# A change to a kernel

A Trainium2 kernel in raw Bass. Each change is traced through the code before it is run; then its result is given, and at the end why.

## The inputs

The reference program's inputs, by name, type and shape:

~~~text
L0_attn_x: float32 [4, 1024, 128]
L0_attn_w_down_q: float32 [64, 128]
L0_attn_w_down_kv: float32 [64, 128]
L0_attn_w_up_q: float32 [1024, 64]
L0_attn_w_up_k: float32 [1024, 64]
L0_attn_w_up_v: float32 [1024, 64]
L0_attn_w_out: float32 [128, 1024]
L0_attn_ln_scale: float32 [128]
L0_attn_ln_bias: float32 [128]
L0_ffn_router_kernel_DE: float32 [128, 8]
L0_ffn_kernel_gating_EDF: float32 [8, 128, 256]
L0_ffn_kernel_up_EDF: float32 [8, 128, 256]
L0_ffn_kernel_down_EFD: float32 [8, 256, 128]
~~~

## The kernel

This version passes the check below. Parts that the changes do not touch are left out, as marked.

~~~python
from contextlib import ExitStack
from itertools import count
import numpy as np
import concourse.bass as bass
from concourse import mybir
F32 = mybir.dt.float32
F32R = mybir.dt.float32r
F16 = mybir.dt.float16
BF16 = mybir.dt.bfloat16
U32 = mybir.dt.uint32
ALU = mybir.AluOpType
ACT = mybir.ActivationFunctionType
AX = mybir.AxisListType.X
P = 128
B, S, D = 4, 1024, 128
H, DH = 16, 64
E, F = 8, 256
LN_EPS = 1e-5
ROPE_BASE = 10000.0
SCALE = 1.0 / 8.0
TILES = S // P
HALF = 512
CHUNKS = S // HALF
PAIRS = H // 2
STEPS = 16
FT = F // P
VW = 130
VLO = VW - DH
WBLOCKS = 5
LAST = PAIRS * B - 1
EXPERT_UNITS = CHUNKS * E
TURNS = EXPERT_UNITS * FT
ROUTE_TURNS = (22, 24, 25, 26, 27, 28, 29, 30)
SPLIT_LAG = 2
DOWN_LAG = 4
HALF_TILES = HALF // P
ROUTE = 17
FEED = ([("proj", a, c, swap) for a in range(2) for c in range(CHUNKS) for swap in range(2)]
        + [("value", 0, c, 0) for c in range(CHUNKS)]
        + [("max", 0, t, c) for t in range(TILES) for c in range(CHUNKS)]
        + [("max", 1, t, c) for t in range(2) for c in range(CHUNKS)] + [("turn", 0, 0, 0)]
        + [("max", 1, t, c) for t in range(2, TILES) for c in range(CHUNKS)] + [("turn", 1, 0, 0)])
NFEED = len(FEED)
LAST_MAX = [("max", a, TILES - 1, CHUNKS - 1) for a in range(2)]
FEED_AT = {job: n for n, job in enumerate(FEED)}
ATTN = [("attn", 0, c, 0) for c in range(CHUNKS)]
OUT = [("out", 0, c, 0) for c in range(CHUNKS)]
FEED_IN = {0: FEED[0:3], 1: FEED[3:6], 2: FEED[6:8], 3: FEED[8:10], 4: FEED[10:12], 5: FEED[12:16], 6: FEED[16:18],
           7: FEED[18:22], 8: FEED[22:24], 9: FEED[24:27], 10: FEED[27:30], 11: FEED[30:33], 12: FEED[33:36],
           13: FEED[36:39], 14: FEED[39:43], 15: FEED[43:44]}
FINISH_IN = {6: ATTN, 8: OUT}
SCORE_BANKS, JOB_BANKS = 3, 3
KEY_TILES = 2 * STEPS
WEIGHTS_STEP, WOUT_STEP = 4, 12
POOL_STEPS = (4, 6, 7, 8, 10, 11, 12, 14)
DVE_STEPS = tuple(s for s in range(STEPS) if s not in POOL_STEPS)
LAG = 2
def jobs_in(step, feeds, finishes):
    return (FINISH_IN.get(step, []) if finishes else []) + (FEED_IN.get(step, []) if feeds else [])
IN_ORDER = [job for step in range(STEPS) for job in jobs_in(step, True, True)]
BANK_OF = {job: n % JOB_BANKS for n, job in enumerate(IN_ORDER)}
def low_parts_done(step):
    own = POOL_STEPS if step % STEPS in POOL_STEPS else DVE_STEPS
    return own is POOL_STEPS, len(own) * (step // STEPS) + own.index(step % STEPS) + 1
def program(nc, x, w_pairs, w_out, w_down, ln_scale, ln_bias, router, w_gate, w_up, w_dn,
            rope_cos, rope_sin, identity, expert_rows, expert_ids, out):
    with ExitStack() as ctx:
        def sb(name, shape, dt=F32, where=ctx):
            return where.enter_context(nc.sbuf_tensor(name, shape, dt))
        def sem(name):
            return ctx.enter_context(nc.semaphore(name))
        psum = ctx.enter_context(nc.psum_tensor("psum", [P, 8, HALF], F32))
        score_ps = [psum[:, i] for i in range(SCORE_BANKS)]
        bank = [psum[:, SCORE_BANKS + i] for i in range(JOB_BANKS)]
        outacc = psum[:, 6:8]
        latent_ps = [psum[:, 2 * i:2 * i + 2] for i in range(2)]
        turn_ps = psum[:, 4:6]
        gate_ps = [psum[:, i] for i in range(2)]
        up_ps = [psum[:, 2 + i] for i in range(2)]
        wrow_ps = psum[:, 4]
        down_ps = psum[:, 5]
        side_ps = [psum[:, 6 + i] for i in range(2)]
        def flat(t):
            return t.rearrange("p a n -> p (a n)")
        ident = sb("ident", [P, P])
        eps = sb("eps", [P, 1])
        spare = sb("spare", [P, 16])
        raw_two = sb("raw_two", [P, 2 * E * F])
        x_front = raw_two[:].rearrange("p (t d) -> p t d", d=D)
        oacc = sb("oacc", [D, B, S])
        moments_x = sb("moments_x", [P, B * TILES, 2])
        rstd_x = sb("rstd_x", [P, B * TILES])
        stats = sb("stats", [P, TILES, 6])
        moments = sb("moments", [P, TILES, 2])
        sdev = sb("sdev", [P, TILES])
        rstd = sb("rstd", [P, TILES])
        with ExitStack() as phase:
            def sb1(name, shape, dt=F32):
                return sb(name, shape, dt, phase)
            cos_sb = sb1("cos_sb", [P, S])
            sin_sb = sb1("sin_sb", [P, S])
            scale_sb = sb1("scale_sb", [P, 1])
            bias_sb = sb1("bias_sb", [P, 1])
            wd_sb = sb1("wd_sb", [D, 4 * DH])
            c_both = [[sb1(f"c_both{i}{b}", [P, S], F32R) for b in range(B)] for i in range(2)]
            w_raw = sb1("w_raw", [P, WBLOCKS, P])
            w_hi = sb1("w_hi", [P, WBLOCKS, P], F32R)
            w_lo = sb1("w_lo", [P, WBLOCKS, P], F32R)
            wo_raw = sb1("wo_raw", [P, D])
            wo_hi = sb1("wo_hi", [P, D], F32R)
            wo_lo = sb1("wo_lo", [P, D], F32R)
            vsl = [sb1(f"vsl{i}", [P, TILES, 2, VW], F16) for i in range(2)]
            t_sin = [sb1(f"t_sin{i}", [P, HALF]) for i in range(2)]
            rot = [sb1(f"rot{i}", [P, S]) for i in range(2)]
            qk_hi = [sb1(f"qk_hi{i}", [P, S], F32R) for i in range(2)]
            q_both = [[sb1(f"q_both{i}{h}", [P, S], F32R) for h in range(2)] for i in range(2)]
            k_twice = [[sb1(f"k_twice{i}{h}", [P, S], F32R) for h in range(2)] for i in range(2)]
            q_max = [sb1(f"q_max{h}", [DH + 2, S], F32R) for h in range(2)]
            k_ones = [sb1(f"k_ones{h}", [DH + 2, S], F32R) for h in range(2)]
            row_max = [sb1(f"row_max{h}", [P, CHUNKS, TILES]) for h in range(2)]
            max_all = [sb1(f"max_all{h}", [P, TILES]) for h in range(2)]
            max_parts = [sb1(f"max_parts{h}", [P, 2 * TILES], F32R) for h in range(2)]
            max_turned = [sb1(f"max_turned{h}", [2 * TILES, P], F32R) for h in range(2)]
            probs = [sb1(f"probs{i}", [P, 2, HALF]) for i in range(4)]
            probs_lo = [sb1(f"probs_lo{i}", [P, 2, HALF], F16) for i in range(4)]
            o_sb = [sb1(f"o_sb{i}", [P, 2, 2, VW]) for i in range(2)]
            o_sum = [sb1(f"o_sum{i}", [P, 4, DH]) for i in range(2)]
            o_rden = [sb1(f"o_rden{i}", [P, 4]) for i in range(2)]
            attn = sb1("attn", [P, TILES, P])
            o_part = [sb1(f"o_part{c}", [D, HALF]) for c in range(CHUNKS)]
            aT_hi = sb1("aT_hi", [P, S], F32R)
            aT_lo = sb1("aT_lo", [P, S], F32R)
            n_front = probs[0][:].rearrange("p a (t d) -> p (a t) d", d=D)
            hT = rot[0]
            var_y = sb1("var_y", [P, TILES])
            rstd_y = sb1("rstd_y", [P, TILES])
            sdev_y = sb1("sdev_y", [P, TILES])
        router_sb = sb("router_sb", [D, E])
        ids_sb = sb("ids_sb", [P, TILES, E])
        rows_in = sb("rows_in", [2 * E, E * P])
        rows_r = sb("rows_r", [2 * E, E * P], F32R)
        x_all = sb("x_all", [P, B * TILES, D])
        raw_down = sb("raw_down", [P, E * FT * D])
        stage = [raw_two[:, 0:E * F], raw_two[:, E * F:2 * E * F], raw_down[:]]
        wg_hi = sb("wg_hi", [D, E * F], F32R)
        wg_lo = sb("wg_lo", [D, E * F], F32R)
        wu_hi = sb("wu_hi", [D, E * F], F32R)
        wu_lo = sb("wu_lo", [D, E * F], F32R)
        wn_hi = sb("wn_hi", [P, E * FT * D], F32R)
        wn_lo = sb("wn_lo", [P, E * FT * D], F32R)
        ln_st = [sb(f"ln_st{k}", [P, TILES, 6]) for k in range(3)]
        ln_mv = [sb(f"ln_mv{k}", [P, TILES, 2]) for k in range(3)]
        ln_dev = [sb(f"ln_dev{k}", [P, TILES]) for k in range(3)]
        ln_inv = [sb(f"ln_inv{k}", [P, TILES]) for k in range(3)]
        out_shift = sb("out_shift", [P, TILES])
        o_now = sb("o_now", [D, S])
        y_sb = sb("y_sb", [P, TILES, D])
        res_sb = sb("res_sb", [P, TILES, D])
        n1_sb = sb("n1_sb", [P, TILES, D])
        z_sb = sb("z_sb", [P, TILES, D])
        moe_sb = sb("moe_sb", [P, TILES, D])
        nf_sb = sb("nf_sb", [P, TILES, D])
        zT = sb("zT", [D, S])
        zT_hi = sb("zT_hi", [D, S], F32R)
        zT_lo = sb("zT_lo", [D, S], F32R)
        lg = sb("lg", [P, TILES, E])
        lmax = sb("lmax", [P, TILES])
        lexp = sb("lexp", [P, TILES, E])
        lsum = sb("lsum", [P, TILES])
        lrec = sb("lrec", [P, TILES])
        pr = sb("pr", [P, TILES, E])
        top = sb("top", [P, TILES, 8])
        top_at = sb("top_at", [P, TILES, 8], U32)
        top_f = sb("top_f", [P, TILES, 8])
        gap = sb("gap", [P, TILES])
        egap = sb("egap", [P, TILES])
        eden = sb("eden", [P, TILES])
        w_1 = sb("w_1", [P, TILES])
        w_2 = sb("w_2", [P, TILES])
        hot_1 = sb("hot_1", [P, TILES, E])
        hot_2 = sb("hot_2", [P, TILES, E])
        hot_w1 = sb("hot_w1", [P, TILES, E])
        hot_w2 = sb("hot_w2", [P, TILES, E])
        wfull = sb("wfull", [P, TILES, E])
        w_high = sb("w_high", [P, TILES, E], F32R)
        w_both = sb("w_both", [P, TILES, 2 * E])
        wT = sb("wT", [2 * E, S], F32R)
        act_sb = [sb(f"act_sb{i}", [P, HALF]) for i in range(2)]
        wrow_sb = [sb(f"wrow_sb{i}", [P, HALF]) for i in range(2)]
        actw_sb = [sb(f"actw_sb{i}", [P, HALF]) for i in range(2)]
        fuse = [sb(f"fuse{i}", [P, HALF]) for i in range(4)]
        f_hi = [sb(f"f_hi{i}", [P, HALF], F32R) for i in range(4)]
        f_lo = [sb(f"f_lo{i}", [P, HALF], F32R) for i in range(4)]
        dT = sb("dT", [D, HALF])
        consts_in, fills_done, x_in = sem("consts_in"), sem("fills_done"), sem("x_in")
        x_first, x_rest = sem("x_first"), sem("x_rest")
        ln_stats, ln_moments, ln_sdev, ln_rstd = sem("ln_stats"), sem("ln_moments"), sem("ln_sdev"), sem("ln_rstd")
        ln_steps, y_sdev, ln_y_inverse, n_ready = sem("ln_steps"), sem("y_sdev"), sem("ln_y_inverse"), sem("n_ready")
        n_turned, h_done = sem("n_turned"), sem("h_done")
        c_ready, c_hi_done, c_lo_done = sem("c_ready"), sem("c_hi_done"), sem("c_lo_done")
        raw_in, w_hi_done, w_done, v_hi_done = sem("raw_in"), sem("w_hi_done"), sem("w_done"), sem("v_hi_done")
        wo_in, wo_hi_done, wo_done = sem("wo_in"), sem("wo_hi_done"), sem("wo_done")
        aux_ready, aux_taken = sem("aux_ready"), sem("aux_taken")
        out_ready, attn_taken, aT_hi_done = sem("out_ready"), sem("attn_taken"), sem("aT_hi_done")
        out_copied, out_added = sem("out_copied"), sem("out_added")
        rope_sum, qk_hi_done, qk_lo_done = sem("rope_sum"), sem("qk_hi_done"), sem("qk_lo_done")
        both_in = [sem("both_in0"), sem("both_in1")]
        score_in = [sem("score_in0"), sem("score_in1")]
        max_whole = sem("max_whole")
        max_hi, max_split = sem("max_hi"), sem("max_split")
        rows_put = [sem("rows_put0"), sem("rows_put1")]
        scores_ready, probs_done = sem("scores_ready"), sem("probs_done")
        lo_dve, lo_pool = sem("lo_dve"), sem("lo_pool")
        pv_done, o_copied, o_recip, o_added, o_done = (
            sem("pv_done"), sem("o_copied"), sem("o_recip"), sem("o_added"), sem("o_done"))
        o_moved, o_turned, y_done, res_done, x1_done = (
            sem("o_moved"), sem("o_turned"), sem("y_done"), sem("res_done"), sem("x1_done"))
        econsts_in, rows_done = sem("econsts_in"), sem("rows_done")
        stage_in = [sem(f"stage_in{i}") for i in range(3)]
        stage_hi, stage_lo = sem("stage_hi"), sem("stage_lo")
        st_done, mv_done, dev_done, inv_done = (
            [sem(f"{name}{k}") for k in range(3)] for name in ("st_done", "mv_done", "dev_done", "inv_done"))
        n1_done, z_done, nf_done = sem("n1_done"), sem("z_done"), sem("nf_done")
        z_turned, z_copied, z_hi_done, z_lo_done = sem("z_turned"), sem("z_copied"), sem("z_hi_done"), sem("z_lo_done")
        logits_ready, route_dve, route_act = sem("logits_ready"), sem("route_dve"), sem("route_act")
        w_turned, wT_done = sem("w_turned"), sem("wT_done")
        gate_ready, wrow_ready, up_ready, down_done = (
            sem("gate_ready"), sem("wrow_ready"), sem("up_ready"), sem("down_done"))
        act_done, wrow_done, actw_done = sem("act_done"), sem("wrow_done"), sem("actw_done")
        fuse_done, f_hi_done, f_lo_done = sem("fuse_done"), sem("f_hi_done"), sem("f_lo_done")
        dT_done, d_turned, d_taken, result_done, stored = (
            sem("dT_done"), sem("d_turned"), sem("d_taken"), sem("result_done"), sem("stored"))
        experts = [(w_gate, wg_hi, wg_lo), (w_up, wu_hi, wu_lo), (w_dn, wn_hi, wn_lo)]
        first_consts = ((ident, identity), (cos_sb, rope_cos), (sin_sb, rope_sin), (scale_sb, ln_scale),
                        (bias_sb, ln_bias), (wd_sb, w_down))
        expert_consts = ((router_sb, router), (ids_sb, expert_ids), (rows_in, expert_rows))
        block = ctx.enter_context(nc.Block())
        def batch_of(t, b):
            return t[:, bass.ds(b * TILES, TILES), :]
        def in_dram(t, b):
            return t[bass.ds(b, 1)].rearrange("b (t p) d -> p (b t) d", p=P)
        @block.sync
        def _(sp):
            for dst, src in first_consts:
                sp.dma_start(dst[:], src).then_inc(consts_in, 16)
            for b in range(B):
                sp.dma_start(batch_of(x_front, b), in_dram(x, b)).then_inc(x_in, 16)
            def load_weights(pair):
                sp.dma_start(w_raw[:], w_pairs[bass.ds(pair, 1)].rearrange("a p c n -> p (a c) n")).then_inc(raw_in, 16)
                sp.dma_start(wo_raw[:], w_out[bass.ds(pair, 1)].rearrange("a p n -> (a p) n")).then_inc(wo_in, 16)
            load_weights(0)
            def put(dst, src, h, signal):
                sp.dma_start(dst.bitcast(F32), src[h * DH:(h + 1) * DH, :].bitcast(F32)).then_inc(signal, 16)
            def feed(n, par, first):
                sp.wait_ge(qk_hi_done, 2 * n + 2)
                for h in range(2):
                    put(q_both[par][h][0:DH, :], qk_hi[0], h, both_in[h])
                    put(k_twice[par][h][0:DH, :], qk_hi[1], h, both_in[h])
                    put(k_twice[par][h][DH:P, :], qk_hi[1], h, both_in[h])
                    if h == 0:
                        sp.wait_ge(qk_lo_done, 2 * n + 1)
                    put(q_both[par][h][DH:P, :], rot[0], h, both_in[h])
                sp.wait_ge(qk_lo_done, 2 * n + 2)
                for h in range(2):
                    if not first:
                        sp.wait_ge(scores_ready, n * KEY_TILES - (KEY_TILES // 2) * (1 - h))
                    put(q_max[h][0:DH, :], qk_hi[0], h, score_in[h])
                    put(k_ones[h][0:DH, :], rot[1], h, score_in[h])
                    sp.wait_ge(aux_taken, n * NFEED + (FEED_AT[("turn", h, 0, 0)] + 1))
                    for part in range(2):
                        sp.dma_start(q_max[h][DH + part:DH + part + 1, :].bitcast(F32),
                                     max_turned[h][part * TILES:(part + 1) * TILES, :].bitcast(F32)).then_inc(rows_put[h], 16)
            feed(0, 0, True)
            feed(1, 1, False)
            sp.wait_ge(n_ready, B)
            for n in range(2):
                sp.dma_start(stage[n], experts[n][0]).then_inc(stage_in[n], 16)
            with sp.Fori(0, PAIRS - 1) as pair:
                sp.wait_ge(w_done, pair + 1)
                sp.wait_ge(wo_done, pair + 1)
                load_weights(pair + 1)
                for k in range(2, B + 2):
                    feed(pair * B + k, k % 2, False)
            for n in range(PAIRS * B - B + 2, PAIRS * B):
                feed(n, n % 2, False)
            sp.wait_ge(out_added, 2 * PAIRS * B)
            sp.dma_start(batch_of(x_all, 0), in_dram(x, 0)).then_inc(x_first, 16)
            for dst, src in expert_consts:
                sp.dma_start(dst[:], src).then_inc(econsts_in, 16)
            sp.dma_start(stage[2], experts[2][0]).then_inc(stage_in[2], 16)
            for b in range(1, B):
                sp.dma_start(batch_of(x_all, b), in_dram(x, b)).then_inc(x_rest, 16)
            with sp.Fori(0, B) as b:
                sp.wait_ge(result_done, b + 1)
                sp.dma_start(in_dram(out, b), batch_of(x_all, b)).then_inc(stored, 16)
            sp.wait_ge(stored, 16 * B)
        @block.tensor
        def _(pe):
            def free(n, m, before):
                if before in ATTN:
                    pe.wait_ge(attn_taken, 2 * m + (ATTN.index(before) + 1))
                elif before in OUT:
                    pe.wait_ge(out_copied, 2 * m + (OUT.index(before) + 1))
                elif before is not None:
                    pe.wait_ge(aux_taken, n * NFEED + (FEED_AT[before] + 1))
            def feed_job(n, b, bank, which):
                kind, a, t, c = which
                if kind == "proj":
                    for w in (w_hi, w_lo):
                        mm = pe.matmul(bank, w[:, 2 * a + c, :], c_both[a][b][:, t * HALF:(t + 1) * HALF],
                                       start=w is w_hi, stop=w is w_lo)
                elif kind == "value":
                    for i in range(HALF // P):
                        for w in (w_hi, w_lo):
                            k0 = t * HALF + i * P
                            mm = pe.matmul(bank[:, i * P:(i + 1) * P], c_both[1][b][:, k0:k0 + P], w[:, 4, :],
                                           start=w is w_hi, stop=w is w_lo)
                elif kind == "max":
                    if which == ("max", 0, 0, 0):
                        pe.wait_ge(qk_hi_done, 2 * n + 2)
                    rows = slice(a * DH, (a + 1) * DH)
                    mm = pe.matmul(bank, qk_hi[0][rows, t * P:(t + 1) * P], qk_hi[1][rows, c * HALF:(c + 1) * HALF],
                                   start=True, stop=True)
                else:
                    pe.wait_ge(max_split, 2 * n + (a + 1))
                    mm = pe.transpose(bank[0:2 * TILES, 0:P], max_parts[a][:].bitcast(F32), ident[:])
                mm.then_inc(aux_ready, 1)
            def turn_attention(m, bank, c):
                pe.wait_ge(o_done, m * 4 + (3 + c))
                for t in range(HALF // P):
                    mm = pe.transpose(bank[:, t * P:(t + 1) * P], attn[:, c * (HALF // P) + t, :], ident[:])
                mm.then_inc(out_ready, 1)
            def project_out(m, bank, c):
                pe.wait_ge(attn_taken, 2 * m + (c + 1))
                for k, (w, a) in enumerate(((wo_hi, aT_hi), (wo_lo, aT_hi), (wo_hi, aT_lo))):
                    mm = pe.matmul(bank, w[:], a[:, c * HALF:(c + 1) * HALF], start=k == 0, stop=k == 2)
                mm.then_inc(out_ready, 1)
            def score(g, par, s, i, first):
                h, qh, kp = s // 8, s % 8 // 4, s % 4
                tile = 2 * s + i
                at = tile % SCORE_BANKS
                if tile >= SCORE_BANKS:
                    pe.wait_ge(probs_done, g * KEY_TILES + (tile - SCORE_BANKS + 1))
                elif not first:
                    pe.wait_ge(probs_done, g * KEY_TILES - ((KEY_TILES - 1 - at) % SCORE_BANKS))
                if i == 0 and s % 8 == 0:
                    pe.wait_ge(both_in[h], 64 * g + 64)
                    pe.wait_ge(score_in[h], 32 * g + 32)
                    pe.wait_ge(rows_put[h], 32 * g + 32)
                k0 = (2 * kp + i) * P
                pe.matmul(score_ps[at], k_twice[par][h][:, k0:k0 + P],
                          q_both[par][h][:, qh * HALF:(qh + 1) * HALF], start=True, stop=False)
                mm = pe.matmul(score_ps[at], k_ones[h][:, k0:k0 + P],
                               q_max[h][:, qh * HALF:(qh + 1) * HALF], start=False, stop=True)
                mm.then_inc(scores_ready, 1)
            def values(g, par, s, i, first):
                t = s % STEPS
                h, kp = t // 8, t % 4
                pool, count = low_parts_done(s)
                if i == 0:
                    if s == 0:
                        pe.wait_ge(aux_taken, g * NFEED + (FEED_AT[("value", 0, 1, 0)] + 1))
                    if kp == 0 and not (first and s == 0):
                        pe.wait_ge(o_copied, g * 4 + s // 4)
                    pe.wait_ge(lo_pool if pool else lo_dve, g * len(POOL_STEPS if pool else DVE_STEPS) + count)
                high = probs[t % 4][:, i, :].bitcast(BF16).rearrange("p (n two) -> p n two", two=2)
                v = vsl[par][:, 2 * kp + i, h, :]
                for q in range(4):
                    acc = outacc[:, q // 2, q % 2 * VW:(q % 2 + 1) * VW]
                    opens = kp == 0 and i == 0 and q % 2 == 0
                    pe.matmul(acc, high[:, q * P:(q + 1) * P, 1], v, start=opens, stop=False, skip_group_check=True)
                    mm = pe.matmul(acc[:, 0:VLO], probs_lo[t % 4][:, i, q * P:(q + 1) * P], v[:, 0:VLO],
                                   start=False, stop=kp == 3 and i == 1, skip_group_check=True)
                if i == 1:
                    mm.then_inc(pv_done, 1)
            def attend(g, b, pair, feeds, finishes):
                par = b % 2
                in_bank = {BANK_OF[job]: (g, job) for job in FEED}
                for s in range(STEPS):
                    jobs = jobs_in(s, feeds, finishes)
                    for k in range(4):
                        if k < 2:
                            score(g, par, s, k, not finishes)
                        elif s >= LAG or finishes:
                            values(g, par if s >= LAG else 1 - par, s - LAG, k - 2, not finishes)
                        if k < len(jobs):
                            which, at = jobs[k], BANK_OF[jobs[k]]
                            free(in_bank[at][0], g - 1, in_bank[at][1])
                            if which in ATTN:
                                turn_attention(g - 1, bank[at], which[2])
                            elif which in OUT:
                                if which == OUT[0] and b == 1:
                                    pe.wait_ge(wo_done, pair + 1)
                                project_out(g - 1, bank[at], which[2])
                            else:
                                if which == FEED[0] and b == B - 1:
                                    pe.wait_ge(w_done, pair + 2)
                                feed_job(g + 1, (b + 1) % B, bank[at], which)
                            in_bank[at] = (g + 1, which)
            pe.wait_ge(consts_in, 16 * len(first_consts))
            pe.wait_ge(fills_done, 1)
            for b in range(B):
                pe.wait_ge(n_ready, b + 1)
                if b:
                    pe.wait_ge(h_done, b)
                for t in range(TILES):
                    mm = pe.transpose(flat(turn_ps)[:, t * P:(t + 1) * P], n_front[:, t, :], ident[:])
                mm.then_inc(n_turned, 1)
                pe.wait_ge(h_done, b + 1)
                if b:
                    pe.wait_ge(c_lo_done, 2 * b)
                for i in range(2):
                    for c in range(CHUNKS):
                        mm = pe.matmul(latent_ps[i][:, c, :], wd_sb[:, i * P:(i + 1) * P], hT[:, c * HALF:(c + 1) * HALF],
                                       start=True, stop=True)
                    mm.then_inc(c_ready, 1)
            pe.wait_ge(c_lo_done, 2 * B)
            pe.wait_ge(w_done, 1)
            in_bank = {}
            for which in FEED:
                at = BANK_OF[which]
                free(0, None, in_bank.get(at))
                feed_job(0, 0, bank[at], which)
                in_bank[at] = which
            attend(0, 0, 0, True, False)
            with pe.Fori(0, PAIRS - 1) as pair:
                for b in range(1, B):
                    attend(pair * B + b, b, pair, True, True)
                attend(pair * B + B, 0, pair + 1, True, True)
            for b in range(1, B):
                attend(LAST - (B - 1 - b), b, PAIRS - 1, b < B - 1, True)
            for s in range(STEPS, STEPS + LAG):
                for i in range(2):
                    values(LAST, (B - 1) % 2, s - LAG, i, False)
            free(None, LAST - 1, OUT[-1])
            for c in range(CHUNKS):
                turn_attention(LAST, bank[BANK_OF[ATTN[c]]], c)
            for c in range(CHUNKS):
                project_out(LAST, bank[BANK_OF[OUT[c]]], c)
            def turn_tokens(side, src, at, signal):
                for t in range(HALF_TILES):
                    mm = pe.transpose(side_ps[side][:, t * P:(t + 1) * P], src(at * HALF_TILES + t), ident[:])
                mm.then_inc(signal, 1)
            def channels(t):
                return o_now[:, t * P:(t + 1) * P]
            def normed(t):
                return z_sb[:, t, :]
            def expert_sums(t):
                return dT[:, t % HALF_TILES * P:(t % HALF_TILES + 1) * P]
            def router_logits(n):
                pe.wait_ge(z_copied, CHUNKS * n + CHUNKS)
                for t in range(TILES):
                    mm = pe.matmul(side_ps[0][:, t * E:(t + 1) * E], zT[:, t * P:(t + 1) * P], router_sb[:],
                                   start=True, stop=True)
                mm.then_inc(logits_ready, 1)
            def turn_routing(n):
                pe.wait_ge(route_dve, ROUTE * n + ROUTE)
                for c in range(CHUNKS):
                    for t in range(HALF_TILES):
                        mm = pe.transpose(side_ps[1 - c][0:2 * E, t * P:(t + 1) * P],
                                          w_both[:, c * HALF_TILES + t, :], ident[:])
                    mm.then_inc(w_turned, 1)
            def hidden(dst, w_hi, w_lo, e, ft, c):
                f0 = e * F + ft * P
                for k, (w, z) in enumerate(((w_hi, zT_hi), (w_lo, zT_hi), (w_hi, zT_lo))):
                    mm = pe.matmul(dst, w[:, f0:f0 + P], z[:, c * HALF:(c + 1) * HALF], start=k == 0, stop=k == 2)
                return mm
            def down(b, v, first=False):
                c, e, ft = v % TURNS // (E * FT), v % (E * FT) // FT, v % FT
                if e == 0 and ft == 0 and not (first and c == 0):
                    pe.wait_ge(dT_done, CHUNKS * b + c)
                pe.wait_ge(f_lo_done, TURNS * b + (v + 1))
                w0 = (e * FT + ft) * D
                for k, (w, f) in enumerate(((wn_hi, f_hi), (wn_lo, f_hi), (wn_hi, f_lo))):
                    mm = pe.matmul(down_ps, w[:, w0:w0 + D], f[v % 4][:],
                                   start=e == 0 and ft == 0 and k == 0, stop=e == E - 1 and ft == FT - 1 and k == 2)
                mm.then_inc(down_done, 1)
            def spread_weights(b, u, first):
                c, e = u // E, u % E
                if e == 0:
                    pe.wait_ge(wT_done, CHUNKS * b + (c + 1))
                if not first:
                    pe.wait_ge(wrow_done, EXPERT_UNITS * b + u)
                pe.matmul(wrow_ps, rows_r[:, e * P:(e + 1) * P], wT[:, c * HALF:(c + 1) * HALF],
                          start=True, stop=True).then_inc(wrow_ready, 1)
            def expert_turns(b, first, front):
                n = b + 1
                for v in range(TURNS):
                    c, u, e, ft = v // (E * FT), v // FT, v % (E * FT) // FT, v % FT
                    if v % (E * FT) == 0:
                        pe.wait_ge(z_lo_done, CHUNKS * b + (c + 1))
                    if not first or v >= 2:
                        pe.wait_ge(act_done, TURNS * b + (v - 1))
                    hidden(gate_ps[v % 2], wg_hi, wg_lo, e, ft, c).then_inc(gate_ready, 1)
                    if v == 0:
                        spread_weights(b, 0, first)
                    if ft == FT - 1 and v < TURNS - 1:
                        spread_weights(b, u + 1, False)
                    if not first or v >= 2:
                        pe.wait_ge(fuse_done, TURNS * b + (v - 1))
                    hidden(up_ps[v % 2], wu_hi, wu_lo, e, ft, c).then_inc(up_ready, 1)
                    if not first or v >= DOWN_LAG:
                        down(b, v - DOWN_LAG, first)
                    if v == 2 and front:
                        pe.wait_ge(o_moved, n + 1)
                        pe.wait_ge(wT_done, CHUNKS * b + 2)
                        turn_tokens(1, channels, 0, o_turned)
                        turn_tokens(0, channels, 1, o_turned)
                    if v == 6 and not first:
                        pe.wait_ge(res_done, CHUNKS * n + 2) if front else pe.wait_ge(wT_done, CHUNKS * b + 2)
                        pe.wait_ge(dT_done, CHUNKS * b)
                        turn_tokens(0, expert_sums, 1, d_turned)
                    if v == 19 and front:
                        if not first:
                            pe.wait_ge(d_taken, CHUNKS * b)
                        pe.wait_ge(z_done, CHUNKS * n + 1)
                        turn_tokens(0, normed, 0, z_turned)
                    if v == 20 and front:
                        pe.wait_ge(res_done, CHUNKS * n + 2)
                        pe.wait_ge(z_done, CHUNKS * n + 2)
                        turn_tokens(1, normed, 1, z_turned)
                    if v == 21 and front:
                        router_logits(n)
                    if v == 24:
                        pe.wait_ge(z_copied, CHUNKS * n + 2) if front else pe.wait_ge(wT_done, CHUNKS * b + 1)
                        pe.wait_ge(dT_done, CHUNKS * b + 1)
                        turn_tokens(1, expert_sums, 0, d_turned)
                    if v == 31 and front:
                        pe.wait_ge(d_taken, CHUNKS * b + 1)
                        turn_routing(n)
            pe.wait_ge(o_moved, 1)
            turn_tokens(1, channels, 0, o_turned)
            turn_tokens(0, channels, 1, o_turned)
            pe.wait_ge(z_done, 1)
            turn_tokens(0, normed, 0, z_turned)
            pe.wait_ge(z_done, 2)
            turn_tokens(1, normed, 1, z_turned)
            pe.wait_ge(econsts_in, 16 * len(expert_consts))
            router_logits(0)
            turn_routing(0)
            pe.wait_ge(rows_done, 1)
            pe.wait_ge(stage_lo, len(experts))
            expert_turns(0, True, True)
            with pe.Fori(0, B - 2) as i:
                expert_turns(i + 1, False, True)
            expert_turns(B - 1, False, False)
            for v in range(DOWN_LAG):
                down(B, v - DOWN_LAG)
            pe.wait_ge(dT_done, CHUNKS * B)
            turn_tokens(0, expert_sums, 1, d_turned)
        @block.scalar
        def _(act):
            def split_weights(pair):
                act.wait_ge(raw_in, 16 * pair + 16)
                act.activation(w_hi[:], w_raw[:], ACT.Copy).then_inc(w_hi_done, 1)
            def split_output(pair):
                act.wait_ge(wo_in, 16 * pair + 16)
                act.activation(wo_hi[:], wo_raw[:], ACT.Copy).then_inc(wo_hi_done, 1)
            def sdev_of(k, variances):
                act.wait_ge(ln_moments, k)
                act.activation(sdev[:], variances, ACT.Sqrt, bias=eps[:]).then_inc(ln_sdev, 1)
            def split_rotated(n, a, first):
                act.wait_ge(rope_sum, n * 4 + (2 * a + 2))
                if not first:
                    act.wait_ge(score_in[1], 32 * n)
                act.activation(qk_hi[a][:], rot[a][:], ACT.Copy).then_inc(qk_hi_done, 1)
            def split_values(n, par, c):
                which = ("value", 0, c, 0)
                tiles = HALF // P
                act.wait_ge(aux_ready, n * NFEED + (FEED_AT[which] + 1))
                act.activation(vsl[par][:, c * tiles:(c + 1) * tiles, :, 0:DH],
                               bank[BANK_OF[which]].rearrange("p (t h d) -> p t h d", h=2, d=DH),
                               ACT.Copy).then_inc(v_hi_done, 1)
            def split_attention(m, c):
                act.wait_ge(out_ready, 4 * m + (c + 1))
                act.activation(aT_hi[:, c * HALF:(c + 1) * HALF], bank[BANK_OF[ATTN[c]]], ACT.Copy).then_inc(aT_hi_done, 1)
            def copy_projected(m, c):
                act.wait_ge(out_ready, 4 * m + (c + 3))
                act.activation(o_part[c][:], bank[BANK_OF[OUT[c]]], ACT.Copy).then_inc(out_copied, 1)
            def exponent(g, s, i):
                tile = 2 * s + i
                act.wait_ge(scores_ready, g * KEY_TILES + (tile + 1))
                act.activation(probs[s % 4][:, i, :], score_ps[tile % SCORE_BANKS], ACT.Exp,
                               scale=SCALE).then_inc(probs_done, 1)
            def copy_out(g, s):
                act.wait_ge(pv_done, g * STEPS + (s + 1))
                act.activation(o_sb[s // 4 % 2][:].rearrange("p a q n -> p a (q n)"), outacc[:, :, 0:2 * VW],
                               ACT.Copy).then_inc(o_copied, 1)
            def normalise(g, s):
                half = s // 4
                act.wait_ge(o_added, g * 4 + (half + 1))
                act.wait_ge(o_recip, g * 4 + (half + 1))
                t = s % STEPS
                h, qh = t // 8, t % 8 // 4
                for q in range(4):
                    last = act.activation(attn[:, qh * 4 + q, h * DH:(h + 1) * DH], o_sum[half % 2][:, q, :], ACT.Copy,
                                          scale=o_rden[half % 2][:, q:q + 1])
                last.then_inc(o_done, 1)
            def lagged(g, s, finishes):
                if s % 4 == 2 and (s >= 6 or finishes):
                    copy_out(g, s - 3)
                if s % 4 == 1 and (s >= 9 or finishes):
                    normalise(g, s - 6)
# ... lines 604 to 629 left out
            split_weights(0)
            act.wait_ge(consts_in, 16 * len(first_consts))
            for b in range(B):
                if b:
# ... lines 634 to 663 left out
            def deviations(k, n):
                act.wait_ge(mv_done[k], n + 1)
                act.activation(ln_dev[k][:], ln_mv[k][:, :, 1], ACT.Sqrt, bias=eps[:]).then_inc(dev_done[k], 1)
            def copy_input(n, c):
                act.wait_ge(z_turned, CHUNKS * n + (c + 1))
                act.activation(zT[:, c * HALF:(c + 1) * HALF], side_ps[c], ACT.Copy).then_inc(z_copied, 1)
            def split_input(n, c):
                cols = slice(c * HALF, (c + 1) * HALF)
                act.wait_ge(z_copied, CHUNKS * n + 2)
                act.activation(zT_hi[:, cols], zT[:, cols], ACT.Copy).then_inc(z_hi_done, 1)
            def router_exp(n):
                act.wait_ge(route_dve, ROUTE * n + 2)
                act.activation(lexp[:], lg[:], ACT.Exp).then_inc(route_act, 1)
            def chosen_exp(n):
                act.wait_ge(route_dve, ROUTE * n + 7)
                act.activation(egap[:], gap[:], ACT.Exp).then_inc(route_act, 1)
            def copy_routing(n, c):
                act.wait_ge(w_turned, CHUNKS * n + (c + 1))
                act.activation(wT[:, c * HALF:(c + 1) * HALF], side_ps[1 - c][0:2 * E, :], ACT.Copy).then_inc(wT_done, 1)
            def copy_sums(count, chunks, alone=False):
                act.wait_ge(down_done, count)
                if not alone:
                    act.wait_ge(d_turned, chunks - 1)
                act.activation(dT[:], down_ps, ACT.Copy).then_inc(dT_done, 1)
            def normalise_output(n, quarter):
                if not quarter:
                    act.wait_ge(inv_done[2], 2 * n + 2)
                for k in range(TILES // 4):
                    t = quarter * (TILES // 4) + k
                    last = act.activation(nf_sb[:, t, :], moe_sb[:, t, :], ACT.Identity, scale=ln_inv[2][:, t:t + 1],
                                          bias=out_shift[:, t:t + 1])
                if quarter == 3:
                    last.then_inc(nf_done, 1)
            def high(b, v, first=False):
                act.wait_ge(fuse_done, TURNS * b + (v + 1))
                if not (first and v < 4):
                    act.wait_ge(down_done, TURNS * b + (v - 3))
                act.activation(f_hi[v % 4][:], fuse[v % 4][:], ACT.Copy).then_inc(f_hi_done, 1)
            def copy_weights(b, u):
                act.wait_ge(wrow_ready, EXPERT_UNITS * b + (u + 1))
                act.activation(wrow_sb[u % 2][:], wrow_ps, ACT.Copy).then_inc(wrow_done, 1)
# ... lines 705 to 772 left out
        def _(dve):
# ... lines 774 to 781 left out
            def split_weights(pair):
                dve.wait_ge(w_hi_done, pair + 1)
                dve.tensor_tensor(w_lo[:], w_raw[:], w_hi[:], ALU.subtract).then_inc(w_done, 1)
            def split_output(pair):
                dve.wait_ge(wo_hi_done, pair + 1)
                dve.tensor_tensor(wo_lo[:], wo_raw[:], wo_hi[:], ALU.subtract).then_inc(wo_done, 1)
            spares = count()
            def standing():
                at = next(spares) % 16
                dve.memset(spare[:, at:at + 1], 0.0)
            def moments_of(k, src, into, inverse):
                standing()
# ... lines 794 to 804 left out
            def normalise(src, dst, means, inverse, tiles=range(TILES)):
                for t in tiles:
                    last = dve.tensor_scalar(dst[:, t, :], src[:, t, :], means[:, t, 0:1], inverse[:, t:t + 1],
                                             ALU.subtract, ALU.mult)
                return last
# ... lines 810 to 826 left out
            def feed_job(n, par, which, first):
                at = FEED_AT[which]
                kind, a, t, c = which
                src = bank[BANK_OF[which]]
                if kind != "value":
                    dve.wait_ge(aux_ready, n * NFEED + (at + 1))
                if kind == "proj":
                    k = 2 * a + t
# ... lines 835 to 852 left out
            def negate_maxima(n, a, step):
                if step == 0:
                    dve.wait_ge(aux_taken, n * NFEED + (FEED_AT[LAST_MAX[a]] + 1))
                    dve.tensor_tensor(max_all[a][:], row_max[a][:, 0, :], row_max[a][:, 1, :], ALU.max).then_inc(max_whole, 1)
                elif step == 1:
                    dve.wait_ge(max_whole, 2 * n + (a + 1))
                    dve.tensor_scalar(max_parts[a][:, 0:TILES], max_all[a][:], -1.0, None, ALU.mult).then_inc(max_hi, 1)
                else:
                    dve.wait_ge(max_hi, 2 * n + (a + 1))
                    dve.scalar_tensor_tensor(out=max_parts[a][:, TILES:2 * TILES], in0=max_all[a][:], scalar=-1.0,
                                             in1=max_parts[a][:, 0:TILES], op0=ALU.mult, op1=ALU.subtract).then_inc(max_split, 1)
            def split_attention(m, c):
                cols = slice(c * HALF, (c + 1) * HALF)
                dve.wait_ge(aT_hi_done, CHUNKS * m + (c + 1))
                dve.tensor_tensor(aT_lo[:, cols], bank[BANK_OF[ATTN[c]]], aT_hi[:, cols], ALU.subtract).then_inc(attn_taken, 1)
            def low(g, s):
                dve.wait_ge(probs_done, g * KEY_TILES + (2 * s + 2))
                p = probs[s % 4][:].rearrange("p a n -> p (a n)")
                dve.tensor_tensor(probs_lo[s % 4][:].rearrange("p a n -> p (a n)"), p,
                                  p.bitcast(BF16).rearrange("p (n two) -> p n two", two=2)[:, :, 1],
                                  ALU.subtract).then_inc(lo_dve, 1)
            def lagged(g, s, finishes):
                if (s >= 1 or finishes) and s <= STEPS and (s - 1) % STEPS in DVE_STEPS:
                    low(g, s - 1)
                if s % 4 == 3 and (s >= 7 or finishes):
                    half = (s - 4) // 4
                    dve.wait_ge(o_copied, g * 4 + (half + 1))
                    sums = o_sb[half % 2][:].rearrange("p a q n -> p (a q) n")[:, :, DH]
                    dve.reciprocal(o_rden[half % 2][:], sums).then_inc(o_recip, 1)
# ... lines 882 to 901 left out
            split_weights(0)
            dve.wait_ge(consts_in, 16 * len(first_consts))
            for b in range(B + 1):
                if b < B:
# ... lines 906 to 911 left out
            for which in FEED:
                feed_job(0, 0, which, True)
                if which in LAST_MAX:
                    for step in range(3):
                        negate_maxima(0, LAST_MAX.index(which), step)
            attend(0, 0, 0, True, False)
            with dve.Fori(0, PAIRS - 1) as pair:
# ... lines 919 to 927 left out
            def move_projected(n):
                dve.tensor_copy(o_now[:], oacc[:, bass.ds(n, 1), :].rearrange("p a n -> p (a n)")).then_inc(o_moved, 1)
            def attention_residual(n, half):
                normalise(batch_of(x_all, n), y_sb, batch_of(moments_x, n), rstd_x[:, bass.ds(n * TILES, TILES)],
                          half_of(half)).then_inc(y_done, 1)
            def add_residual(n, c):
                tiles = slice(c * HALF_TILES, (c + 1) * HALF_TILES)
                dve.wait_ge(y_done, CHUNKS * n + (c + 1))
                dve.wait_ge(o_turned, CHUNKS * n + (c + 1))
                dve.tensor_tensor(res_sb[:, tiles, :], side_ps[1 - c].rearrange("p (t d) -> p t d", d=D), y_sb[:, tiles, :],
                                  ALU.add).then_inc(res_done, 1)
            def statistics(k, n, src, half):
                if k == 2 or k == 0 and not half:
                    standing()
                for t in range(half * HALF_TILES, (half + 1) * HALF_TILES):
                    last = dve.bn_stats(ln_st[k][:, t, :], src[:, t, :])
                if half:
                    last.then_inc(st_done[k], 1)
            def means_of(k, n):
                dve.wait_ge(st_done[k], n + 1)
                standing()
                for t in range(TILES):
                    last = dve.bn_aggr(ln_mv[k][:, t, :], ln_st[k][:, t, :])
                last.then_inc(mv_done[k], 1)
            def inverses(k, n):
                dve.wait_ge(dev_done[k], n + 1)
                dve.reciprocal(ln_inv[k][:], ln_dev[k][:]).then_inc(inv_done[k], 1)
            def output_shift(n):
                dve.wait_ge(inv_done[2], 2 * n + 1)
                dve.scalar_tensor_tensor(out=out_shift[:], in0=ln_mv[2][:, :, 0], scalar=-1.0, in1=ln_inv[2][:],
                                         op0=ALU.mult, op1=ALU.mult).then_inc(inv_done[2], 1)
            def half_of(half):
                return range(half * HALF_TILES, (half + 1) * HALF_TILES)
            def normalise_attention(n, half):
                if not half:
                    dve.wait_ge(inv_done[0], n + 1)
                normalise(res_sb, n1_sb, ln_mv[0], ln_inv[0], half_of(half)).then_inc(n1_done, 1)
            def add_tokens(n):
                x1 = batch_of(x_all, n)
                dve.wait_ge(n1_done, 2 * n + 2)
                dve.tensor_tensor(x1, x1, n1_sb[:], ALU.add).then_inc(x1_done, 1)
                dve.wait_ge(x1_done, n + 1)
            def normalise_input(n, half):
                if not half:
                    dve.wait_ge(inv_done[1], n + 1)
                normalise(batch_of(x_all, n), z_sb, ln_mv[1], ln_inv[1], half_of(half)).then_inc(z_done, 1)
            def low_input(n, c):
                cols = slice(c * HALF, (c + 1) * HALF)
                dve.wait_ge(z_hi_done, CHUNKS * n + (c + 1))
                dve.tensor_tensor(zT_lo[:, cols], zT[:, cols], zT_hi[:, cols], ALU.subtract).then_inc(z_lo_done, 1)
            def over(t):
                return t.unsqueeze(2).to_broadcast([P, TILES, E])
            def route(n, part):
                def step(ins, k):
                    ins.then_inc(route_dve, 1)
                    dve.wait_ge(route_dve, ROUTE * n + k)
# ... lines 984 to 1021 left out
            def low_hidden(b, v):
                dve.wait_ge(f_hi_done, TURNS * b + (v + 1))
                dve.tensor_tensor(f_lo[v % 4][:], fuse[v % 4][:], f_hi[v % 4][:], ALU.subtract).then_inc(f_lo_done, 1)
            def take_sums(c, side, chunks):
                dve.wait_ge(d_turned, chunks)
                dve.tensor_copy(moe_sb[:, c * HALF_TILES:(c + 1) * HALF_TILES, :].rearrange("p t d -> p (t d)"),
                                side_ps[side]).then_inc(d_taken, 1)
            def expert_turns(b, first, front):
                n = b + 1
                for v in range(TURNS):
# ... lines 1032 to 1038 left out
                    if front:
# ... lines 1040 to 1068 left out
                        if v in ROUTE_TURNS:
                            route(n, ROUTE_TURNS.index(v))
                    if v == 2:
                        low_input(b, 1)
# ... lines 1073 to 1109 left out
            for half in range(CHUNKS):
                normalise_input(0, half)
            dve.wait_ge(econsts_in, 16 * len(expert_consts))
            dve.tensor_copy(rows_r[:], rows_in[:]).then_inc(rows_done, 1)
            low_input(0, 0)
            for part in range(len(ROUTE_TURNS)):
                route(0, part)
            dve.wait_ge(x_rest, 16 * (B - 1))
# ... lines 1118 to 1130 left out
        def _(pool):
            def rope_add(n, at):
                a, t = at // 2, at % 2
                pool.wait_ge(aux_taken, n * NFEED + (FEED_AT[("proj", a, t, 1)] + 1))
                part = rot[a][:, t * HALF:(t + 1) * HALF]
                pool.tensor_tensor(part, part, t_sin[at % 2][:], ALU.add).then_inc(rope_sum, 1)
            def low_rotated(n, a):
                pool.wait_ge(qk_hi_done, 2 * n + (a + 1))
                pool.tensor_tensor(rot[a][:], rot[a][:], qk_hi[a][:].bitcast(F32), ALU.subtract).then_inc(qk_lo_done, 1)
            def low(g, s):
                pool.wait_ge(probs_done, g * KEY_TILES + (2 * s + 2))
                p = probs[s % 4][:].rearrange("p a n -> p (a n)")
                pool.tensor_tensor(probs_lo[s % 4][:].rearrange("p a n -> p (a n)"), p,
                                   p.bitcast(BF16).rearrange("p (n two) -> p n two", two=2)[:, :, 1],
                                   ALU.subtract).then_inc(lo_pool, 1)
            def add_parts(g, s):
                half = (s - 4) // 4
                pool.wait_ge(o_copied, g * 4 + (half + 1))
                sums = o_sb[half % 2][:].rearrange("p a q n -> p (a q) n")
                pool.tensor_tensor(o_sum[half % 2][:], sums[:, :, 0:DH], sums[:, :, VLO:VW], ALU.add).then_inc(o_added, 1)
            def add_projected(m, b, c):
                total = oacc[:, b, c * HALF:(c + 1) * HALF]
                pool.wait_ge(out_copied, 2 * m + (c + 1))
                pool.tensor_tensor(total, total, o_part[c][:], ALU.add).then_inc(out_added, 1)
            def attend(g, b, feeds, finishes):
                for s in range(STEPS):
                    if finishes and s in (9, 10):
                        add_projected(g - 1, (b - 1) % B, s - 9)
                    if s % 4 == 3 and (s >= 7 or finishes):
                        add_parts(g, s)
                    if s - 1 in POOL_STEPS:
                        low(g, s - 1)
                    for at in {0: (0,), 1: (1, 2), 2: (3,)}.get(s, ()) if feeds else ():
                        rope_add(g + 1, at)
                    if feeds and s in (3, 4):
                        low_rotated(g + 1, s - 3)
            for at in range(4):
                rope_add(0, at)
            low_rotated(0, 0)
            low_rotated(0, 1)
# ... lines 1171 to 1182 left out
            def add_output(n):
                x1 = batch_of(x_all, n)
                pool.tensor_tensor(x1, x1, nf_sb[:], ALU.add).then_inc(result_done, 1)
            def expert_turns(b, first):
                for v in range(TURNS):
                    if v == 22 and not first:
                        pool.wait_ge(nf_done, b)
                    pool.wait_ge(act_done, TURNS * b + (v + 1))
                    pool.wait_ge(wrow_done, EXPERT_UNITS * b + (v // FT + 1))
                    if not first or v >= 2:
                        pool.wait_ge(fuse_done, TURNS * b + (v - 1))
                    pool.tensor_tensor(actw_sb[v % 2][:], act_sb[v % 2][:], wrow_sb[v // FT % 2][:],
                                       ALU.mult).then_inc(actw_done, 1)
                    if v == 22 and not first:
                        add_output(b - 1)
# ... lines 1198 to 1203 left out
def rope_tables():
    inv_freq = 1.0 / ROPE_BASE ** (np.arange(0, DH, 2, dtype=np.float32) / DH)
    angles = np.outer(np.arange(S, dtype=np.float32), inv_freq)
    cos = np.concatenate([np.cos(angles), np.cos(angles)], -1)[:, ::2]
    sin = np.concatenate([np.sin(angles), np.sin(angles)], -1)[:, ::2]
    cos = np.repeat(cos, 2, axis=1)
    sin = np.stack([-sin, sin], axis=-1).reshape(S, DH)
    return (np.ascontiguousarray(np.tile(cos, (1, 2)).T.astype(np.float32)),
            np.ascontiguousarray(np.tile(sin, (1, 2)).T.astype(np.float32)))
def kernel(**inputs):
# ... lines 1214 to 1217 left out
    def rows_twice(w):
        return np.concatenate([w.T, w.T], axis=0)
    def swapped(w):
        return w.reshape(H * DH // 2, 2, DH)[:, ::-1].reshape(H * DH, DH)
# ... lines 1222 to 1243 left out
    for name, value in arrays.items():
        fed[f"{name}_dram"] = np.ascontiguousarray(value)
        args[name] = nc.dram_tensor(f"{name}_dram", value.shape, _mybir.dt.from_np(value.dtype), kind="ExternalInput").ap()
    out = nc.dram_tensor("out_dram", (B, S, D), _mybir.dt.float32, kind="ExternalOutput").ap()
# ... lines 1248 to 1251 left out
~~~

## The check

Each version is built for the chip and then run in the instruction-level simulator with its race detector on. The run must end, and the outputs must be finite and agree with the reference within bounds. A version can fail by a data race, a semaphore race, a deadlock, NaN or inf, wrong values, a read of memory that it has not written, or a refusal by the build. The simulator fills memory that was never written with NaN and refuses most reads of bytes that still belong to an earlier tile.

## Change 1, to the kernel above

~~~diff
--- before.py
+++ after.py
@@ -52,7 +52,7 @@
 SCORE_BANKS, JOB_BANKS = 3, 3
 KEY_TILES = 2 * STEPS
 WEIGHTS_STEP, WOUT_STEP = 4, 12
-POOL_STEPS = (4, 6, 7, 8, 10, 11, 12, 14)
+POOL_STEPS = (4, 5, 7, 8, 9, 11, 12, 13, 15)
 DVE_STEPS = tuple(s for s in range(STEPS) if s not in POOL_STEPS)
 LAG = 2
 def jobs_in(step, feeds, finishes):
~~~

### Trace

1. The diff has one hunk. `POOL_STEPS` goes from `(4, 6, 7, 8, 10, 11, 12, 14)`, eight entries, to `(4, 5, 7, 8, 9, 11, 12, 13, 15)`, nine entries. `DVE_STEPS`, derived from it, becomes `(0, 1, 2, 3, 6, 10, 14)`, seven entries. It touches which engine writes `probs_lo[s % 4]`, the semaphores `lo_pool` and `lo_dve`, and the counts from `low_parts_done`.

2. Operands. Both engines' `low` bodies are the same subtraction, from SBUF `probs` into SBUF `probs_lo`. GpSimd has no PSUM access, by the Trainium skill's PSUM page, and this operand pair has none. Moving a step between the engines is legal, and no space changes.

3. Producers in GpSimd. The only printed call is in its `attend`: `for s in range(STEPS)`, `if s - 1 in POOL_STEPS: low(g, s - 1)`. Here s - 1 runs over -1, 0, ..., 14. First trip s=0 tests -1: not in the tuple. s=5 gives step 4, s=6 gives 5, s=8 gives 7, s=9 gives 8, s=10 gives 9, s=12 gives 11, s=13 gives 12, s=14 gives 13. Last trip s=15 tests 14: not in the tuple. That is eight increments of `lo_pool` per `attend`; step 15 is never reached, as no modulus is taken. The old tuple ended at 14, so it was fully covered by this loop.

4. Producers in VectorE. Its `lagged` has `(s >= 1 or finishes) and s <= STEPS and (s - 1) % STEPS in DVE_STEPS`. This one does use the modulus: at s=0 with `finishes`, (−1) % 16 = 15, which took the old step 15 through `low(g, -1)`. Now 15 is not in `DVE_STEPS`, so that call disappears. The other seven steps are matched at s=1, 2, 3, 4, 7, 11 and 15. Question: does any other engine take step 15? The printed `low` callers are these two; none does.

5. Consumer. `values` waits with `pe.wait_ge(lo_pool if pool else lo_dve, g * len(POOL_STEPS if pool else DVE_STEPS) + count)`. For g=0, s=4: index 0, count 1, `lo_pool >= 1`, met by the first GpSimd call. s=9: index 4, count 5, met by the fifth. s=13: index 7, count 8, met by the eighth. `attend(0, ...)` on TensorE runs `values` up to s - LAG = 13, so it ends without step 15.

6. Could g=0 stall sooner? GpSimd's `add_parts(0, 7)` waits for `o_copied >= 1`, which needs `values` through step 3, fed by VectorE. `add_parts(0, 11)` needs step 7, whose `low` is issued at GpSimd s=8, before it. `add_parts(0, 15)` needs step 11, issued at s=12. No cycle there.

7. Could buffer reuse race before then? Step s overwrites `probs[s % 4]` and `probs_lo[s % 4]` of step s-4. Its scores are issued on TensorE after `values` of s-4, which waited for that step's `low`. The Trainium skill's TensorE page says MATMULs complete in program order, so `scores_ready` and then `probs_done` order both rewrites. That closes for either engine assignment.

8. g=1 on TensorE, with `finishes` true. At s=0, `values(1, ..., -2, ...)`: -2 % 16 = 14, now VectorE; count = 7 * (-1) + 6 + 1 = 0, so `lo_dve >= 7`, met by the seventh call of g=0. At s=1, `values(1, ..., -1, 0)`: -1 % 16 = 15, GpSimd; count = 9 * (-1) + 8 + 1 = 0, so the wait is `lo_pool >= 9`. The value after g=0 is 8.

9. Can a ninth increment come from g=1? The next GpSimd `low` is `low(1, 4)`, which waits for `probs_done >= 32 + 10 = 42`. Before its stuck wait TensorE issued tiles 0 to 3 of g=1, so `scores_ready` reaches at most 36, and `exponent` can lift `probs_done` to at most 36. GpSimd waits for 42, and TensorE waits for GpSimd. The cycle is closed on every schedule.

10. Left-out lines: part of VectorE's `attend` and GpSimd's lines 1171 to 1182, where its attends are called, are not shown. GpSimd's printed `attend` has no step 15, and a tail after the loops would be too late for g=1.

11. Forecast: the certain fault is the missing `low` for step 15. The second attention unit stops at `lo_pool >= 9` with the value 8, before any wrong number can be stored. A deadlock is expected.

Verdict before the run: it deadlocks (chance of passing: 2 in 100).

### Result

The version deadlocked.

~~~text
DeadlockException: Deadlock detected!
simulate(): machine quiescent with 23 timeline(s) still parked — deadlock:
  core 0 I-1100: parked on SemWait { wait: SyncWait { sync_type: semaphore, id: 147, ant_name: Some("lo_pool"), wait_mode: sem_ge_reg, wait_value: None, wait_reg: Some("PE_tmp_1097") }, receive_overhead_ns: 29 }
  core 0 I-12454: parked on SemWait { wait: SyncWait { sync_type: semaphore, id: 126, ant_name: Some("aux_taken"), wait_mode: sem_ge_reg, wait_value: None, wait_reg: Some("Pool_tmp_12451") }, receive_overhead_ns: 35 }
  core 0 I-13495: parked on SemWait { wait: SyncWait { sync_type: semaphore, id: 125, ant_name: Some("aux_ready"), wait_mode: sem_ge_reg, wait_value: None, wait_reg: Some("DVE_tmp_9741") }, receive_overhead_ns: 11 }
[cut]
~~~

## Trying a fix

Steps 8 and 9 found it: I-1100 is TensorE's parked `lo_pool` wait, 9 needed and 8 posted. The message is cut. A repair must issue step 15 in every unit, the last included; the end of GpSimd's `attend` does both, while a wrapped call at `s=0` would miss the last.

~~~diff
--- before.py
+++ after.py
@@ -1165,4 +1165,6 @@
                     if feeds and s in (3, 4):
                         low_rotated(g + 1, s - 3)
+                if STEPS - 1 in POOL_STEPS:
+                    low(g, STEPS - 1)
             for at in range(4):
                 rope_add(0, at)
~~~

Each GpSimd `attend` now posts nine `lo_pool` increments, in step order, matching the factor 9 in `values`. The new call waits for `probs_done >= 32 * g + 32`, which TensorE and ScalarE can reach without step 15's low part. The last unit is covered before its tail. The main risk is likely in left-out lines: step 9 now follows the second `add_projected`, so a very late `copy_projected` would close a cycle. That seems improbable. Chance of passing: 88 in 100.

The patched version passed the check.

The run confirms that step 15's low part was what was missing; the patched version was not run on a chip. The patch cures the fault and keeps all nine steps on GpSimd. Every `attend` there now waits for its unit's last exponents before the `rope_add` calls of the next `attend`. Those calls came after these exponents already: TensorE issues FEED[1], which the first of them needs, after the score of tile 1, and that score waits for the same count of `probs_done`. The forecast's worry about `copy_projected` was a guess at left-out lines, and no deadlock came of it. A wrapped test at `s=0`, skipped in the first unit, plus a call after the last unit should also do (not run).

## Why change 1 failed

The deciding rule is in the code: every step in an engine's tuple needs one `low` call on that engine for each unit, in its loop or beside it, because `values` multiplies the unit number by the tuple's length. Before the change, step 15 was safe with VectorE, whose test wraps, while GpSimd's tuple ended at 14, the last step its test can reach. A chip would hang too, since no instruction supplies the missing increment (not run).

The trace in hindsight. Steps 3 and 4 decided it, and step 8 set the figures. Step 9 is false in "GpSimd waits for 42": GpSimd never arrives at `low(1, 4)`. It stops at s=1 in `rope_add(2, 2)`, which needs `aux_taken` at 2·44+6=94 and so FEED[5] of unit 2. TensorE holds that job back behind the `lo_pool` wait, having issued FEED[0] to FEED[4]. The message shows an `aux_taken` wait in a Pool register, and its `aux_ready` wait in a DVE register is likely VectorE's for the same job. The cycle still closes. Step 10's doubt is settled for the failing version: the left-out lines supply no ninth increment in time. The patched version adds the call at the end of `attend`, so the last unit has it too.

To carry over. When a change moves steps between two engines' tuples, check that each engine issues every step given to it, in its loop or beside it, the last one especially: one loop here wraps with `% STEPS` and the other does not. Then compare the increments per unit with the tuple length used in the consumer's wait.
